# A change to a kernel

A Trainium2 kernel in raw Bass. Each change is traced through the code before it is run; then its result is given, and at the end why.

## The inputs

From the reference program:

~~~python
kernel_name = 'mk_sandwich_d2_jaxref_r8_f2f84b'
~~~

The reference program's inputs, by name, type and shape:

~~~text
L0_attn_x: float32 [4, 512, 256]
L0_attn_W_qkv: float32 [256, 768]
L0_attn_b_qkv: float32 [768]
L0_attn_W_out: float32 [256, 256]
L0_attn_b_out: float32 [256]
L0_ffn_Wr: float32 [32, 256]
L0_ffn_br: float32 [32]
L0_ffn_W1: float32 [32, 128, 256]
L0_ffn_W2: float32 [32, 256, 128]
L0_ffn_Ws1: float32 [256, 256]
L0_ffn_Ws2: float32 [256, 256]
L1_attn_W_attn: float32 [256, 768]
L1_attn_W_proj: float32 [256, 256]
L1_attn_lambda_q1: float32 [256]
L1_attn_lambda_k1: float32 [256]
L1_attn_lambda_q2: float32 [256]
L1_attn_lambda_k2: float32 [256]
L1_ffn_ln_w: float32 [256]
L1_ffn_ff_ln_w: float32 [256]
L1_ffn_wq: float32 [256, 2048]
L1_ffn_wk: float32 [256, 512]
L1_ffn_wv: float32 [256, 512]
L1_ffn_wo: float32 [2048, 256]
L1_ffn_gate_w: float32 [256, 8]
L1_ffn_w1: float32 [8, 256, 896]
L1_ffn_w3: float32 [8, 256, 896]
L1_ffn_w2: float32 [8, 896, 256]
~~~

## The kernel

This version passes the check below. Parts that the changes do not touch are left out, as marked.

~~~python
from contextlib import ExitStack
import concourse.bass as bass
from concourse import mybir
F32 = mybir.dt.float32
F32R = mybir.dt.float32r
BF16 = mybir.dt.bfloat16
U32 = mybir.dt.uint32
I32 = mybir.dt.int32
ALU = mybir.AluOpType
ACT = mybir.ActivationFunctionType
AX = mybir.AxisListType
P = 128
B, S, D = 4, 512, 256
KT = D // P
NQ = S // P
# ... lines 16 to 30 left out
class Core:
    def __init__(self, nc, ctx):
# ... lines 33 to 35 left out
        self.identb = self.sb("identb", [P, P], BF16)
        self.causal = self.sb("causal", [P, P], BF16)
        self.mhalf = self.sb("mhalf", [P, NQ], F32)
        self.bank = [ctx.enter_context(nc.psum_tensor(f"bank{i}", [P, 512], F32)) for i in range(8)]
    def sb(self, name, shape, dt):
        return self.ctx.enter_context(self.nc.sbuf_tensor(name, shape, dt))
# ... lines 42 to 50 left out
def hold(eng, spare):
    eng.sem_inc(spare, 1)
class Norm:
    def __init__(self, c, ctx, name):
        nc = c.nc
        def sb(n, shape):
            return ctx.enter_context(nc.sbuf_tensor(f"{name}_{n}", shape, F32))
# ... lines 58 to 91 left out
def load_constants(c, a, iota, before):
    nc = c.nc
    x_in, mask_in, cast = c.sem("x_in"), c.sem("mask_in"), c.sem("cast")
    with ExitStack() as ctx:
        mask = ctx.enter_context(nc.sbuf_tensor("mask", [P, P], F32))
        block = nc.Block()
        with block:
            @block.sync
            def _(sp):
                sp.dma_start(c.ident[:, :], a["ident"]).then_inc(mask_in, 16)
                sp.dma_start(mask[:, :], a["causal"]).then_inc(mask_in, 16)
# ... lines 103 to 107 left out
            def _(v):
                v.wait_ge(mask_in, 64)
                nc.vector.tensor_copy(c.identb[:, :], c.ident[:, :]).then_inc(cast, 1)
                nc.vector.tensor_copy(c.causal[:, :], mask[:, :]).then_inc(cast, 1)
# ... lines 112 to 114 left out
def narrow_projection(c, name, w_qk, w_v, b_qk, b_v, lambdas, q_parts, k_parts, vals):
    nc = c.nc
    with ExitStack() as ctx:
        def sb(n, shape, dt=F32):
            return ctx.enter_context(nc.sbuf_tensor(f"{name}_{n}", shape, dt))
# ... lines 120 to 136 left out
        tr, ps, pv = c.bank[0:2], c.bank[2:6], c.bank[6:8]
# ... lines 138 to 143 left out
        with block:
            @block.sync
            def _(sp):
                sp.sem_inc(parts_free, 1)
# ... lines 148 to 155 left out
                with sp.Fori(0, B) as b:
# ... lines 157 to 161 left out
                    sp.sem_inc(parts_free, 1)
# ... lines 163 to 223 left out
            @block.scalar
            def _(a):
                if lambdas is not None:
                    a.wait_ge(lam_sem, 2)
                    nc.scalar.activation(lam_ex[:, 2:4], lam_ex[:, 0:2], ACT.Exp).then_inc(lam_exp, 1)
                def keep_hT(b):
                    for k in range(KT):
                        a.wait_ge(tr_done, b * KT + k + 3)
                        if k == 0:
                            a.wait_ge(v_done, b * 2 + 2)
                        nc.scalar.copy(hT[:, k, :], tr[k][:, :]).then_inc(hT_ready, 1)
                def group(b, last):
                    for cc in range(4):
                        if cc == 0:
                            a.wait_ge(parts_free, b + 1)
                        a.wait_ge(xp_ready, b * 4 + cc + 5)
                        nc.scalar.copy(parts[:, cc, 0, :], xp[:, cc, :]).then_inc(hi_ready, 1)
                    if not last:
                        keep_hT(b + 1)
                    for cc in range(4):
                        a.wait_ge(r1_ready, b * 4 + cc + 1)
                        nc.scalar.copy(parts[:, cc, 1, :], r1[:, cc, :]).then_inc(mid_ready, 1)
                keep_hT(0)
                with a.Fori(0, B - 1) as b:
                    group(b, False)
                group(B - 1, True)
            @block.tensor
            def _(pe):
                def turn(b):
                    for k in range(KT):
                        for q in range(NQ):
                            if k == 0:
                                pe.wait_ge(h_ready, b * NQ + q + 1)
                            mm = nc.tensor.transpose(tr[k][:, q * P:(q + 1) * P], h[:, q, k * P:(k + 1) * P], c.ident[:, :])
                        mm.then_inc(tr_done, 1)
                def group(b, last):
                    pe.wait_ge(hT_ready, b * KT + KT)
                    for cc in range(4):
                        pe.wait_ge(xp_ready, b * 4 + cc + 1)
                        for k in range(KT):
                            mm = nc.tensor.matmul(ps[cc][:, :], wqk[:, k, cc * P:(cc + 1) * P], hT[:, k, :],
                                                  start=(k == 0), stop=(k == KT - 1))
                        mm.then_inc(qk_done, 1)
                    for q in range(NQ):
                        if q % 2 == 0:
                            pe.wait_ge(v_kept, b * 4 + q + 2)
                        for k in range(KT):
                            mm = nc.tensor.matmul(pv[q // 2][:, (q % 2) * D:(q % 2 + 1) * D], hT[:, k, q * P:(q + 1) * P],
                                                  wv[:, k, :], start=(k == 0), stop=(k == KT - 1))
                        if q % 2:
                            mm.then_inc(v_done, 1)
                    if not last:
                        turn(b + 1)
                pe.sem_inc(tr_done, KT)
                pe.sem_inc(v_done, 2)
                pe.sem_inc(xp_ready, 4)
                pe.sem_inc(v_kept, 4)
                pe.wait_ge(w_in, 16 * n_w)
                turn(0)
                with pe.Fori(0, B - 1) as b:
                    group(b, False)
                group(B - 1, True)
def grouped_attention(c, name, q_src, k_src, vals, out):
    nc = c.nc
    width = [(qt + 1) * P for qt in range(NQ)]
    STEPS = B * H
    PRODUCTS = [(0, 0), (0, 1), (1, 0)]
    with ExitStack() as ctx:
        def sb(n, shape, d=F32):
            return ctx.enter_context(nc.sbuf_tensor(f"{name}_{n}", shape, d))
        def sem(n):
            return c.sem(f"{name}_{n}")
        qs = [sb(f"q{s}", [P, 4, S]) for s in range(2)]
        ks = [sb(f"k{s}", [P, 1, S]) for s in range(2)]
        probs = [sb(f"probs{i}", [P, NQ, S]) for i in range(2)]
        pT = [[sb(f"pT{i}_{part}", [P, NQ, S], F32R) for part in ("high", "low")] for i in range(2)]
        vq = [[sb(f"v{i}_{part}", [P, NQ, GD], F32R) for part in ("high", "low")] for i in range(2)]
        nmax, rsum, rinv = sb("nmax", [P, 8, NQ]), sb("rsum", [P, 8, NQ]), sb("rinv", [P, 8, NQ])
        o_slot = [sb(f"o{i}", [P, S]) for i in range(2)]
        loaded = [sem("loaded0"), sem("loaded1")]
# ... lines 304 to 316 stand in the diff
            def _(sp):
                def load_quad(quad, s):
                    for dst, src in ((qs[s], q_src), (ks[s], k_src)):
                        sp.dma_start(dst[:, :, :], src[bass.ds(quad, 1), :, :, :].rearrange("a p u s -> p (a u) s")
                                     ).then_inc(loaded[s], 16)
                def store(n, j):
                    sp.wait_ge(o_ready, n + 3)
                    sp.dma_start(out[bass.ds(n, 1), :, :].rearrange("a p s -> p (a s)"), o_slot[j % 2][:, :]).then_inc(o_free[j % 2], 16)
                for s in range(2):
                    load_quad(s, s)
                    sp.sem_inc(o_free[s], 16)
                with sp.Fori(1, 8) as m:
                    for j in range(8):
                        store(8 * m + (j - 8), j)
                        if j in (2, 6):
                            s = j // 4
                            sp.wait_ge(scores_done, 32 * m + (16 * s - 16))
                            load_quad(2 * m + s, s)
                for j in range(8):
                    store(56 + j, j)
                for i in range(2):
# ... lines 338 to 353 stand in the diff
                    for i, (x, y) in enumerate(PRODUCTS):
                        mm = nc.tensor.matmul(obank[j % 2][:, kt * P:S], vq[s][x][:, kt, :], pT[j % 2][y][:, kt, kt * P:S],
                                              start=(kt == 0 and i == 0), stop=(kt == NQ - 1 and i == 2))
                    if kt == NQ - 1:
                        mm.then_inc(pv_done, 1)
                def step(m, j, following, before):
                    n = 8 * m + j
                    for qt in range(NQ):
                        if qt < NQ - 1:
# ... lines 363 to 371 stand in the diff
                            scores(*following, qt)
                        if before and qt:
# ... lines 374 to 383 stand in the diff
                    for j in range(8):
                        step(m, j, back(m, j, -1), back(m, j, 1))
                for j in range(8):
                    step(7, j, (7, j + 1) if j < 7 else None, back(7, j, 1))
                for kt in range(NQ):
                    values(7, 7, kt)
            @block.scalar
# ... lines 391 to 398 stand in the diff
                    hold(a, spare)
                    nc.scalar.copy(vq[s][0][:, :, :], vals[:, bass.ds(quad, 1), :, :].rearrange("p a k d -> p (a k) d")).then_inc(v_high, 1)
                def step(m, j, first, last):
                    n = 8 * m + j
                    for qt in range(NQ):
                        a.wait_ge(turned, NQ * n + qt + 1)
                        nc.scalar.copy(by_key(pT[j % 2][0], qt), turned_tile(qt)).then_inc(high_ready, 1)
                        if qt == 0:
                            a.wait_ge(rinv_ready, NQ * n + NQ)
                            tile = probs[j % 2][:, NQ - 1, :]
# ... lines 409 to 414 stand in the diff
                        high_values(2 * m + 2, 0, 8 * m + 4)
                high_values(0, 0, None)
                for qt in range(NQ):
                    exponentials(0, 0, qt)
                for j in range(8):
                    step(0, j, True, False)
                with a.Fori(1, 7) as m:
                    for j in range(8):
# ... lines 423 to 428 stand in the diff
                    for j in range(8):
                        for qt in range(NQ - 1):
                            g.wait_ge(rinv_ready, NQ * (8 * m + j) + qt + 1)
                            hold(g, spare)
                            tile = probs[j % 2][:, qt, 0:width[qt]]
                            g.tensor_scalar(tile, tile, rinv[:, j, qt:qt + 1], None, ALU.mult).then_inc(scaled, 1)
            @block.vector
# ... lines 436 to 442 stand in the diff
                    nc.vector.reciprocal(rinv[:, j, qt:qt + 1], rsum[:, j, qt:qt + 1]).then_inc(rinv_ready, 1)
                def low_values(quad, s):
# ... lines 445 to 454 stand in the diff
                            negated_max(*back(m, j, -1), qt)
                        v.wait_ge(high_ready, NQ * (8 * m + j) + qt + 1)
                        nc.vector.tensor_tensor(by_key(pT[j % 2][1], qt), turned_tile(qt), by_key(pT[j % 2][0], qt),
# ... lines 458 to 465 stand in the diff
                        low_values(2 * m + 2, 0)
                for qt in range(NQ):
                    negated_max(0, 0, qt)
                for qt in range(NQ):
                    reciprocal(0, 0, qt)
                low_values(0, 0)
                for j in range(8):
                    step(0, j, True, False)
                with v.Fori(1, 7) as m:
                    for j in range(8):
# ... lines 476 to 483 stand in the diff
    HEADS = B * H
    VW = 32
    def keys(qt):
        return (qt + 1) * P if causal else S
    def first_query(kt):
        return kt * P if causal else 0
    with ExitStack() as ctx:
        def sb(n, shape, d=F32):
            return ctx.enter_context(nc.sbuf_tensor(f"{name}_{n}", shape, d))
        def sem(n):
            return c.sem(f"{name}_{n}")
        qs = [sb(f"q{s}", [P, 4, S], BF16) for s in range(4)]
        ks = [sb(f"k{s}", [P, 4, S], BF16) for s in range(4)]
        probs = [sb(f"probs{i}", [P, NQ, S]) for i in range(2)]
        nmax = sb("nmax", [P, 8, NQ])
        rest = sb("rest", [P, 8, NQ])
        mparts = sb("mparts", [P, NQ, P], BF16)
        mT = [sb(f"mT{i}", [P, S], BF16) for i in range(2)]
        vq = [sb(f"vq{i}", [P, 4, NQ, VW]) for i in range(4)]
        pick_f = sb("pick_f", [P, 8])
        pick = sb("pick", [P, 8, P], BF16)
        oT = sb("oT", [P, S])
        rinv = sb("rinv", [P, NQ, 4])
        loaded = [sem(f"loaded{s}") for s in range(4)]
        rows_done, max_ready, split, max_turned, mT_ready = (
            sem(n) for n in ("rows", "max", "split", "max_turned", "mT"))
        cols_done, exp_done, pv_done, quad_done, oT_ready, o_turned, rinv_ready, o_ready, pick_ready = (
            sem(n) for n in ("cols", "exp", "pv", "quad", "oT", "o_turned", "rinv", "o", "pick"))
        spare, zeroed, held = sem("carry"), sem("zeroed"), sem("held")
        cbank, rbank, obank, mbank = c.bank[0:2], c.bank[2:4], c.bank[4:6], c.bank[6]
        def in_turn(b, h):
            return b + h // H, h % H
        block = nc.Block()
        with block:
            @block.sync
            def _(sp):
                def load_quad(quad, s):
                    for j in range(8):
                        for dst, src, part in ((qs[s], q_parts, Q_PART[j]), (ks[s], k_parts, K_PART[j])):
                            sp.dma_start(dst[16 * j:16 * (j + 1), :, :],
                                         src[part, bass.ds(quad, 1), :, :].rearrange("a (u d) s -> d (a u) s", d=HD)
                                         ).then_inc(loaded[s], 16)
                for s in range(4):
                    load_quad(s, s)
                with sp.Fori(1, B) as b:
                    for s in range(4):
                        sp.wait_ge(cols_done, b * (NQ * H) + (4 * NQ * (s + 1) - NQ * H))
                        load_quad(4 * b + s, s)
            @block.tensor
            def _(pe):
                def rows(b, h, qt):
                    s, u, w = h // 4, h % 4, keys(qt)
                    if u == 0 and qt == 0:
                        pe.wait_ge(loaded[s], (b + 1) * 256)
                    pe.wait_ge(max_ready, NQ * (H * b + h) + qt + 1)
                    mm = nc.tensor.matmul(rbank[qt % 2][:, 0:w], qs[s][:, u, qt * P:(qt + 1) * P], ks[s][:, u, 0:w],
                                          start=True, stop=not causal)
                    if causal:
                        mm = nc.tensor.matmul(rbank[qt % 2][:, w - P:w], c.identb[:, :], c.causal[:, :], start=False, stop=True)
                    mm.then_inc(rows_done, 1)
                def turn_maxima():
                    for qt in range(NQ):
                        mm = nc.tensor.matmul(mbank[:, qt * P:(qt + 1) * P], mparts[:, qt, :], c.identb[:, :],
                                              start=True, stop=True)
                    mm.then_inc(max_turned, 1)
                def cols(b, h, kt):
                    s, u, g, lo = h // 4, h % 4, h // 8, first_query(kt)
                    if h % 8 == 0 and kt == 0:
                        pe.wait_ge(mT_ready, 2 * b + g + 1)
                    dst = cbank[kt % 2]
                    nc.tensor.matmul(dst[:, lo:S], ks[s][:, u, kt * P:(kt + 1) * P], qs[s][:, u, lo:S], start=True, stop=False)
                    if causal:
                        nc.tensor.matmul(dst[:, lo:lo + P], c.causal[:, :], c.identb[:, :], start=False, stop=False)
                    nc.tensor.matmul(dst[:, lo:S], pick[:, h % 8, :], mT[g][:, lo:S], start=False, stop=True
                                     ).then_inc(cols_done, 1)
                def values(b, h, kt):
                    u, lo = h % 4, first_query(kt)
                    if u == 0 and kt == 0:
                        pe.wait_ge(held, 4 * b + h // 4 + 1)
                        pe.wait_ge(o_ready, 4 * b + h // 4 + 1)
                    mm = nc.tensor.matmul(obank[h // 4 % 2][VW * u:VW * (u + 1), lo:S], vq[h // 4][:, u, kt, :], probs[h % 2][:, kt, lo:S],
                                          start=(kt == 0), stop=(kt == NQ - 1))
                    if kt == NQ - 1:
                        mm.then_inc(pv_done, 1)
                def turn_quad(b, quad):
                    pe.wait_ge(oT_ready, 4 * b + quad + 1)
                    for qt in range(NQ):
                        mm = nc.tensor.transpose(obank[quad % 2][:, qt * P:(qt + 1) * P], oT[:, qt * P:(qt + 1) * P], c.ident[:, :])
                    mm.then_inc(o_turned, 1)
                def step(b, h, last):
                    for kt in range(NQ):
                        pe.wait_ge(exp_done, NQ * (H * b + h) + kt + 1)
                        if not (last and h == H - 1 and kt >= 2):
                            cols(*in_turn(b, h + (kt + 2) // NQ), (kt + 2) % NQ)
                        if not (last and h + LEAD >= H):
                            rows(*in_turn(b, h + LEAD), kt)
                        values(b, h, kt)
                        if h % 4 == 0 and h and kt == 1:
                            turn_quad(b, h // 4 - 1)
                        if h % 8 == 6 and kt == 3 and not (last and h == H - 2):
# ... lines 584 to 587 left out
                pe.sem_inc(max_ready, 2)
                pe.sem_inc(o_ready, 2)
                pe.sem_inc(max_turned, 1)
# ... lines 591 to 604 left out
            def _(a):
                def keep_maxima(b, g):
                    a.wait_ge(max_turned, 2 * b + g + 2)
                    nc.scalar.copy(mT[g][:, :], mbank[:, :]).then_inc(mT_ready, 1)
                def step(b, h, last):
                    for kt in range(NQ):
                        a.wait_ge(cols_done, NQ * (H * b + h) + kt + 1)
                        if kt == 0:
                            a.wait_ge(pv_done, H * b + h + 1)
                        lo = first_query(kt)
                        nc.scalar.activation(probs[h % 2][:, kt, lo:S], cbank[kt % 2][:, lo:S], ACT.Exp).then_inc(exp_done, 1)
                        if h % 8 == 7 and kt == 0 and not (last and h == H - 1):
                            keep_maxima(*((b, 1) if h < 8 else (b + 1, 0)))
                a.sem_inc(pv_done, 2)
# ... lines 619 to 625 left out
            def _(g):
# ... lines 627 to 632 left out
                def split_maxima(n):
# ... lines 634 to 636 left out
                    g.tensor_copy(part(0), nmax[:, :, :]).then_inc(split, 1)
                    g.wait_ge(split, n * 4 + 1)
                    g.tensor_tensor(rest[:, :, :], nmax[:, :, :], part(0), ALU.subtract).then_inc(split, 1)
# ... lines 640 to 644 left out
                def hold_values(b, quad):
                    g.wait_ge(pv_done, H * b + (1 if quad < 2 else 4))
# ... lines 647 to 654 left out
            def _(v):
                def maxima(b, h, qt, first=False):
                    if h % 8 == 0 and qt == 0 and not first:
                        v.wait_ge(split, 8 * b + 4 * (h // 8) - 2)
                    v.wait_ge(rows_done, NQ * (H * b + h) + qt + 1)
                    nc.vector.tensor_reduce(nmax[:, h % 8, qt:qt + 1], rbank[qt % 2][:, 0:keys(qt)], AX.X, ALU.max,
                                            negate=True).then_inc(max_ready, 1)
                def keep_quad(b, quad):
                    v.wait_ge(pv_done, H * b + 4 * quad + 6)
                    nc.vector.tensor_copy(oT[:, :], obank[quad % 2][:, :]).then_inc(oT_ready, 1)
                def divide_quad(b, quad):
                    v.wait_ge(o_turned, 4 * b + quad + 1)
                    o = obank[quad % 2][:, :].rearrange("p (q u w) -> p q u w", q=NQ, w=VW)
# ... lines 668 to 670 left out
                    nc.vector.tensor_tensor(dst,
                                            o[:, :, :, 0:HD], rinv[:, :, :].unsqueeze(3).to_broadcast([P, NQ, 4, HD]),
                                            ALU.mult).then_inc(o_ready, 1)
# ... lines 674 to 685 left out
                nc.vector.tensor_reduce(pick_f[:, :], c.ident[:, 0:24].rearrange("p (t j) -> p j t", t=3), AX.X,
# ... lines 687 to 697 left out
def narrow_output(c, name, attended, w_out, bias, factor):
    nc = c.nc
    with ExitStack() as ctx:
        def sb(n, shape):
            return ctx.enter_context(nc.sbuf_tensor(f"{name}_{n}", shape, F32))
# ... lines 703 to 708 left out
        w_in, o_ready, tr_done, oT_ready, y_done, y_ready, t_ready, x_ready, spare = (
            sem(n) for n in ("w_in", "o_ready", "tr_done", "oT_ready", "y_done", "y_ready", "t_ready", "x_ready", "spare"))
        tr, py = c.bank[0:2], c.bank[2:4]
        n_w = 1 + (bias is not None)
        block = nc.Block()
        with block:
# ... lines 715 to 720 left out
            def _(g):
                def keep_o(b):
                    g.wait_ge(tr_done, b * KT + KT)
                    hold(g, spare)
                    g.tensor_copy(o[:, :, :], attended[:, bass.ds(b * NQ, NQ), :]).then_inc(o_ready, 1)
# ... lines 726 to 731 left out
            def _(pe):
                def turn(b):
                    pe.wait_ge(o_ready, b + 1)
# ... lines 735 to 749 left out
                pe.sem_inc(tr_done, KT)
                pe.sem_inc(y_done, 2)
                pe.sem_inc(y_ready, 2)
# ... lines 753 to 790 left out
def router_input(c, name, src, rms, col_scale, w_router, bias, n_experts, hT_all, h_all, logits,
                 h_slots=None):
    nc = c.nc
    with ExitStack() as ctx:
        def sb(n, shape):
            return ctx.enter_context(nc.sbuf_tensor(f"{name}_{n}", shape, F32))
# ... lines 797 to 808 left out
        tr, pl = c.bank[0:2], c.bank[2]
        n_w = 1 + (bias is not None) + (col_scale is not None)
        block = nc.Block()
        with block:
# ... lines 813 to 848 left out
            def _(g):
                g.sem_inc(kept, kept_per)
# ... lines 851 to 861 left out
            def _(a):
                with a.Fori(0, B) as b:
                    for k in range(KT):
# ... lines 865 to 868 left out
                        if col_scale is None:
                            nc.scalar.copy(hT[:, k, :], tr[k][:, :]).then_inc(hT_ready, 1)
# ... lines 871 to 873 left out
            def _(pe):
                pe.sem_inc(tr_done, KT)
                pe.sem_inc(lg_done, 1)
# ... lines 877 to 897 left out
def sigmoid_gates(c, name, logits, iota, gates):
    nc = c.nc
    KG, EG = 4, E0 // G0
    with ExitStack() as ctx:
        def sb(n, shape, dt=F32):
            return ctx.enter_context(nc.sbuf_tensor(f"{name}_{n}", shape, dt))
# ... lines 904 to 912 left out
        with block:
            @block.scalar
            def _(a):
                nc.scalar.activation(ex[:, :, :], logits[:, :, :], ACT.Exp, scale=-1.0).then_inc(ex_ready, 1)
            @block.vector
            def _(v):
                nv = nc.vector
                link = Chain(v, step).link
                def top8(scores):
                    for t in range(NT):
                        ins = nv.max(top[:, t, :], scores[:, t, :])
                    link(ins)
                    for t in range(NT):
                        ins = nv.max_index(idx[:, t, :], top[:, t, :], scores[:, t, :])
                    link(ins)
                    link(nv.tensor_copy(idxf[:, :, :], idx[:, :, :]))
                def among(out, n, k):
# ... lines 930 to 932 left out
                    link(nv.tensor_reduce(out, e, AX.X, ALU.add))
# ... lines 934 to 937 left out
                for i, (x, y, op) in enumerate(((0, 1, ALU.max), (0, 1, ALU.min), (2, 3, ALU.max), (2, 3, ALU.min))):
# ... lines 939 to 952 left out
                link(nv.tensor_reduce(den[:, 0, :], sel[:, :, :], AX.X, ALU.add))
# ... lines 954 to 957 left out
def relu2_experts(c, name, hT, gates, w, acc):
# ... lines 959 to 962 left out
    with ExitStack() as ctx:
        def sb(n, shape, dt=F32):
            return ctx.enter_context(nc.sbuf_tensor(f"{name}_{n}", shape, dt))
# ... lines 966 to 975 left out
        ph, py = c.bank[0:4], c.bank[4:8]
# ... lines 977 to 979 left out
        with block:
# ... lines 981 to 993 left out
            def _(pe):
# ... lines 995 to 1005 left out
                def down(p, u, s):
# ... lines 1007 to 1009 left out
                    for q in range(NQ):
                        for n, (x, y) in enumerate(PRODUCTS):
# ... lines 1012 to 1028 left out
            def _(a):
                def split_weights(p, s, count, first=False):
                    a.wait_ge(loaded[s], 16 * count)
                    if not first:
                        a.wait_ge(y_done, 8 * p - 7)
                    nc.scalar.copy(wp[s][0][:, :, :], ws[s][:, :, :]).then_inc(w_high, 1)
                def unit(p, u):
# ... lines 1036 to 1038 left out
                    nc.scalar.copy(ap[0][:, u % 4, :], act[:, u % 4, :]).then_inc(act_high, 1)
                split_weights(0, 0, 1, True)
                for g in range(B):
                    for k in range(KT):
                        nc.scalar.copy(hp[0][:, k, g * S:(g + 1) * S], hT[:, k, g * S:(g + 1) * S]).then_inc(h_high, 1)
# ... lines 1044 to 1069 left out
            def _(v):
# ... lines 1071 to 1087 left out
                v.sem_inc(acc_done, 2 * NQ)
# ... lines 1089 to 1131 left out
def grouped_projection(c, name, a, z, vals, q_dram, k_dram):
# ... lines 1133 to 1135 left out
    with ExitStack() as ctx:
        def sb(n, shape):
            return ctx.enter_context(nc.sbuf_tensor(f"{name}_{n}", shape, F32))
# ... lines 1139 to 1149 left out
        tr, ps, pv = c.bank[0:2], c.bank[2:6], c.bank[6:8]
        block = nc.Block()
        with block:
            @block.sync
            def _(sp):
                sp.sem_inc(rot_free, 1)
# ... lines 1156 to 1158 left out
                with sp.Fori(0, B) as b:
# ... lines 1160 to 1167 left out
                    sp.sem_inc(rot_free, 1)
# ... lines 1169 to 1190 left out
            def _(g):
                g.sem_inc(rot_ready, 2)
# ... lines 1193 to 1201 left out
            def _(s):
                s.wait_ge(w_in, 64)
                with s.Fori(0, B) as b:
# ... lines 1205 to 1208 left out
                    for q in range(NQ):
                        s.wait_ge(v_done, b * NQ + (q + 1))
                        hold(s, spare)
                        nc.scalar.copy(vals[:, bass.ds(b * KVH, KVH), q, :],
                                       pv[q % 2][:, :].rearrange("p (g d) -> p g d", d=GD)).then_inc(v_kept, 1)
            @block.tensor
            def _(pe):
                pe.sem_inc(tr_done, KT)
                pe.sem_inc(qk_done, NC)
# ... lines 1218 to 1240 left out
def grouped_output(c, name, o_dram, w_out, z):
    nc = c.nc
    with ExitStack() as ctx:
        def sb(n, shape):
            return ctx.enter_context(nc.sbuf_tensor(f"{name}_{n}", shape, F32))
# ... lines 1246 to 1251 left out
        py = c.bank[0:4]
        block = nc.Block()
        with block:
# ... lines 1255 to 1267 left out
            def _(pe):
                pe.sem_inc(z_ready, NQ)
# ... lines 1270 to 1286 left out
def two_highest(c, name, logits, iota, eq, pair):
    nc = c.nc
    K = 2
    with ExitStack() as ctx:
        def sb(n, shape, dt=F32):
            return ctx.enter_context(nc.sbuf_tensor(f"{name}_{n}", shape, dt))
# ... lines 1293 to 1296 left out
        with block:
            @block.scalar
            def _(a):
                a.wait_ge(diff_ready, 1)
                nc.scalar.activation(ex[:, :], diff[:, :], ACT.Exp).then_inc(ex_ready, 1)
# ... lines 1302 to 1319 left out
def routed_slots(c, name, eq, before, iota, pos, block_expert):
    nc = c.nc
    with ExitStack() as ctx:
        def sb(n, shape, dt=F32):
            return ctx.enter_context(nc.sbuf_tensor(f"{name}_{n}", shape, dt))
# ... lines 1325 to 1332 left out
        rank, tile_total = c.bank[0], c.bank[1]
        block = nc.Block()
        with block:
# ... lines 1336 to 1346 left out
            def _(v):
                nv = nc.vector
                link = Chain(v, step).link
                nv.tensor_reduce(chosen[:, :, :], eq[:, :, :, :], AX.X, ALU.add).then_inc(chosen_ready, 1)
# ... lines 1351 to 1354 left out
                for i, d in enumerate((1, 2, 4, 8)):
# ... lines 1356 to 1362 left out
                link(nv.tensor_reduce(nb[:, :], above[:, :, :], AX.X, ALU.add))
                blocks = nb
                for i, d in enumerate((1, 2, 4)):
# ... lines 1366 to 1369 left out
                first = off[1]
                link(nv.tensor_tensor(first[:, :], blocks[:, :], nb[:, :], ALU.subtract))
# ... lines 1372 to 1374 left out
                link(nv.tensor_scalar(off[0][:, :], first[:, :], float(SLOTS), None, ALU.mult))
                link(nv.tensor_tensor(base[:, :, :], base[:, :, :], off[0][:, :].unsqueeze(1).to_broadcast([P, NT, E1]), ALU.add))
                for k in range(2):
                    link(nv.tensor_tensor(prod[:, :, :], base[:, :, :], eq[:, :, :, k], ALU.mult))
                    link(nv.tensor_reduce(posf[:, k, :], prod[:, :, :], AX.X, ALU.add))
                    link(nv.tensor_copy(pos[k][:, :], posf[:, k, :]))
                link(nv.tensor_tensor(cmp[:, :, :], first[:, :].unsqueeze(1).to_broadcast([P, BLOCKS, E1]),
                                      iota[:, 0:BLOCKS].unsqueeze(2).to_broadcast([P, BLOCKS, E1]), ALU.is_le))
                link(nv.tensor_reduce(eb[:, :], cmp[:, :, :], AX.X, ALU.add))
# ... lines 1384 to 1397 left out
def swiglu_blocks(c, name, h_slots, y_slots, w, col_scale, block_expert):
# ... lines 1399 to 1403 left out
    with ExitStack() as ctx:
        def sb(n, shape):
            return ctx.enter_context(nc.sbuf_tensor(f"{name}_{n}", shape, F32))
# ... lines 1407 to 1417 left out
        ph, py, tr = c.bank[0:4], c.bank[4:6], c.bank[6]
        block = nc.Block()
        with block:
            @block.sync
            def _(sp):
# ... lines 1423 to 1429 left out
                for s in range(2):
                    sp.sem_inc(y_free[s], 16)
# ... lines 1432 to 1511 left out
def combine(c, name, y_slots, pos, pair, z):
    nc = c.nc
    with ExitStack() as ctx:
        def sb(n, shape):
            return ctx.enter_context(nc.sbuf_tensor(f"{name}_{n}", shape, F32))
# ... lines 1517 to 1548 left out
def build(nc, a, out):
    with ExitStack() as ctx:
        c = Core(nc, ctx)
        iota = c.sb("iota", [P, E0], F32)
        before = c.sb("before", [P, P], F32)
# ... lines 1554 to 1556 left out
        with ExitStack() as stage:
# ... lines 1558 to 1560 left out
            narrow_attention(c, "a_att", q_parts, k_parts, vals, attended, causal=True)
            narrow_output(c, "a_out", attended, a["a_wout"], a["a_bout"], 1.0)
        c.end_stage()
        with ExitStack() as stage:
            def sb(n, shape):
                return stage.enter_context(nc.sbuf_tensor(n, shape, F32))
# ... lines 1567 to 1572 left out
        with ExitStack() as stage:
# ... lines 1574 to 1577 left out
            narrow_attention(c, "c_att", q_parts, k_parts, vals, attended, causal=False)
# ... lines 1579 to 1590 left out
        with ExitStack() as stage:
            def sb(n, shape):
                return stage.enter_context(nc.sbuf_tensor(n, shape, F32))
# ... lines 1594 to 1614 left out
def laid_out(i):
# ... lines 1616 to 1636 left out
    return {
# ... lines 1638 to 1643 left out
        "causal": np.where(r[None, :] <= r[:, None], 0.0, -1e38).astype(np.float32),
# ... lines 1645 to 1669 left out
~~~

## The check

Each version is built for the chip and then run in the instruction-level simulator with its race detector on. The run must end, and the outputs must be finite and agree with the reference within bounds. A version can fail by a data race, a semaphore race, a deadlock, NaN or inf, wrong values, a read of memory that it has not written, or a refusal by the build. The simulator fills memory that was never written with NaN and refuses most reads of bytes that still belong to an earlier tile.

## Change 1, to the kernel above

~~~diff
--- before.py
+++ after.py
@@ -304,13 +304,14 @@
         o_free = [sem("o_free0"), sem("o_free1")]
         scores_done, max_ready, exp_done, scaled, turned, high_ready, low_ready, v_high, v_low, pv_done, o_ready, rinv_ready, last_scaled, spare = (
             sem(n) for n in ("scores", "max", "exp", "scaled", "turned", "high", "low", "v_high", "v_low", "pv", "o", "rinv", "last_scaled", "carry"))
-        sbank, tbank, obank = c.bank[0:4], c.bank[4:6], c.bank[6:8]
+        stile, ttile = ([c.bank[3 * i + k][:, 0:width[qt]] for qt, k in enumerate((0, 1, 0, 2))] for i in range(2))
+        obank = c.bank[6:8]
         def back(m, j, d):
             return m + (j - d) // 8, (j - d) % 8
         def by_key(t, qt):
             return t[:, 0:qt + 1, qt * P:(qt + 1) * P]
         def turned_tile(qt):
-            return tbank[qt % 2][:, 0:width[qt]].rearrange("p (k q) -> p k q", q=P)
+            return ttile[qt].rearrange("p (k q) -> p k q", q=P)
         block = nc.Block()
         with block:
             @block.sync
@@ -338,16 +339,20 @@
                     sp.wait_ge(o_free[i], 16 * (STEPS // 2 + 1))
             @block.tensor
             def _(pe):
-                def scores(m, j, qt):
+                def scores(m, j, qt, first=False):
                     s, u, w = j // 4, j % 4, width[qt]
                     if u == 0 and qt == 0:
                         pe.wait_ge(loaded[s], (m + 1) * 32)
-                    nc.tensor.matmul(sbank[qt][:, 0:w], qs[s][:, u, qt * P:(qt + 1) * P], ks[s][:, 0, 0:w], start=True, stop=False)
-                    nc.tensor.matmul(sbank[qt][:, w - P:w], c.identb[:, :], c.causal[:, :], start=False, stop=True).then_inc(scores_done, 1)
+                    if qt == 0 and not first:
+                        pe.wait_ge(exp_done, NQ * (8 * m + j) - 1)
+                    if qt == 2:
+                        pe.wait_ge(exp_done, NQ * (8 * m + j) + 1)
+                    nc.tensor.matmul(stile[qt], qs[s][:, u, qt * P:(qt + 1) * P], ks[s][:, 0, 0:w], start=True, stop=False)
+                    nc.tensor.matmul(stile[qt][:, w - P:w], c.identb[:, :], c.causal[:, :], start=False, stop=True).then_inc(scores_done, 1)
                 def values(m, j, kt):
                     n, s = 8 * m + j, j // 4
                     if kt == 0:
-                        pe.wait_ge(low_ready, NQ * n + NQ + 2)
+                        pe.wait_ge(low_ready, NQ * n + NQ + 4)
                         pe.wait_ge(o_ready, n + 1)
                         if j % 4 == 0:
                             pe.wait_ge(v_low, 2 * m + s + 1)
@@ -363,9 +368,9 @@
                             pe.wait_ge(scaled, (NQ - 1) * n + qt + 1)
                         else:
                             pe.wait_ge(last_scaled, n + 1)
-                        pe.wait_ge(low_ready, NQ * n + qt + 1)
+                        pe.wait_ge(low_ready, NQ * n + (3, 2, 5, 4)[qt])
                         for kt in range(qt + 1):
-                            mm = nc.tensor.transpose(tbank[qt % 2][:, kt * P:(kt + 1) * P],
+                            mm = nc.tensor.transpose(ttile[qt][:, kt * P:(kt + 1) * P],
                                                      probs[j % 2][:, qt, kt * P:(kt + 1) * P], c.ident[:, :])
                         mm.then_inc(turned, 1)
                         if following:
@@ -374,10 +379,10 @@
                             values(*before, qt - 1)
                     if before:
                         values(*before, NQ - 1)
-                pe.sem_inc(low_ready, 2)
+                pe.sem_inc(low_ready, NQ)
                 pe.sem_inc(o_ready, 2)
                 for qt in range(NQ):
-                    scores(0, 0, qt)
+                    scores(0, 0, qt, True)
                 for j in range(8):
                     step(0, j, back(0, j, -1), (0, j - 1) if j else None)
                 with pe.Fori(1, 7) as m:
@@ -391,8 +396,12 @@
             def _(a):
                 def exponentials(m, j, qt):
                     a.wait_ge(max_ready, NQ * (8 * m + j) + qt + 1)
-                    nc.scalar.activation(probs[j % 2][:, qt, 0:width[qt]], sbank[qt][:, 0:width[qt]], ACT.Exp,
+                    nc.scalar.activation(probs[j % 2][:, qt, 0:width[qt]], stile[qt], ACT.Exp,
                                          bias=nmax[:, j, qt:qt + 1], accum_out=rsum[:, j, qt:qt + 1]).then_inc(exp_done, 1)
+                def keep(m, j):
+                    a.wait_ge(pv_done, 8 * m + j + 1)
+                    a.wait_ge(o_free[j % 2], 16 * (4 * m + j // 2 + 1))
+                    nc.scalar.copy(o_slot[j % 2][:, :], obank[j % 2][:, :]).then_inc(o_ready, 1)
                 def high_values(quad, s, used):
                     if used is not None:
                         a.wait_ge(pv_done, used)
@@ -409,6 +418,8 @@
                             nc.scalar.activation(tile, tile, ACT.Copy, scale=rinv[:, j, NQ - 1:NQ]).then_inc(last_scaled, 1)
                         if not (last and j == 7):
                             exponentials(*back(m, j, -1), qt)
+                        if qt == 0 and not (first and j < 2):
+                            keep(*back(m, j, 2))
                     if j == 1:
                         high_values(2 * m + 1, 1, None if first else 8 * m)
                     if j == 5 and not last:
@@ -423,6 +434,8 @@
                         step(m, j, False, False)
                 for j in range(8):
                     step(7, j, False, True)
+                keep(7, 6)
+                keep(7, 7)
             @block.gpsimd
             def _(g):
                 with g.Fori(0, STEPS // 8) as m:
@@ -436,7 +449,7 @@
             def _(v):
                 def negated_max(m, j, qt):
                     v.wait_ge(scores_done, NQ * (8 * m + j) + qt + 1)
-                    nc.vector.tensor_reduce(nmax[:, j, qt:qt + 1], sbank[qt][:, 0:width[qt]], AX.X, ALU.max,
+                    nc.vector.tensor_reduce(nmax[:, j, qt:qt + 1], stile[qt], AX.X, ALU.max,
                                             negate=True).then_inc(max_ready, 1)
                 def reciprocal(m, j, qt):
                     v.wait_ge(exp_done, NQ * (8 * m + j) + qt + 1)
@@ -445,10 +458,6 @@
                     v.wait_ge(v_high, quad + 1)
                     nc.vector.tensor_tensor(vq[s][1][:, :, :], vals[:, bass.ds(quad, 1), :, :].rearrange("p a k d -> p (a k) d"),
                                             vq[s][0][:, :, :], ALU.subtract).then_inc(v_low, 1)
-                def keep(m, j):
-                    v.wait_ge(pv_done, 8 * m + j + 1)
-                    v.wait_ge(o_free[j % 2], 16 * (4 * m + j // 2 + 1))
-                    nc.vector.tensor_copy(o_slot[j % 2][:, :], obank[j % 2][:, :]).then_inc(o_ready, 1)
                 def step(m, j, first, last):
                     for qt in range(NQ):
                         if not (last and j == 7):
@@ -458,8 +467,6 @@
                                                 ALU.subtract).then_inc(low_ready, 1)
                         if not (last and j == 7):
                             reciprocal(*back(m, j, -1), qt)
-                        if qt == 0 and not (first and j < 2):
-                            keep(*back(m, j, 2))
                     if j == 1:
                         low_values(2 * m + 1, 1)
                     if j == 5 and not last:
@@ -476,8 +483,6 @@
                         step(m, j, False, False)
                 for j in range(8):
                     step(7, j, False, True)
-                keep(7, 6)
-                keep(7, 7)
 def narrow_attention(c, name, q_parts, k_parts, vals, out, causal):
     nc = c.nc
     LEAD = 10
~~~

### Trace

1. The diff, hunk by hunk.
- Hunk 1: `sbank`/`tbank` become `stile` (qt 0..3 in banks 0,1,0,2) and `ttile` (banks 3,4,3,5). `obank` stays in banks 6,7, and `turned_tile` reads `ttile[qt]`.
- Hunk 2: `scores` gains `first` and two `exp_done` waits. `values` waits for `low_ready` at +4 instead of +2.
- Hunk 3: the transposes' `low_ready` wait becomes 4n+(3,2,5,4)[qt], and they write `ttile[qt]`.
- Hunk 4: `low_ready` is seeded with 4, and the prologue calls `scores(0, 0, qt, True)`.
- Hunks 5 to 7: the exponential reads `stile`. `keep` moves to ScalarE, after the exponential at qt 0, with two tail calls.
- Hunks 8 to 11: the maximum reads `stile`, and VectorE loses `keep`.

2. Names and operands. The old names occurred in `turned_tile`, `scores`, the transposes, `exponentials` and `negated_max`, and all five are replaced. `stile[qt][:, w - P:w]` slices an access pattern, as `o[:, :, :, 0:HD]` does in the narrow attention. The widths 128, 256, 384 and 512 fp32 fit in one 2 KiB bank. `nc.scalar.copy` from fp32 PSUM to fp32 SBUF is legal for ScalarE.

3. Score bank 0: can qt 2 overwrite qt 0 while it is still read? Let n = 8m+j. `scores(n,2)` waits for `exp_done` 4n+1, which is the exponential of (n,0). That instruction waits for `max_ready` 4n+1, so VectorE's read is over too. Going back, `scores(n,0)` waits for 4n-1 = 4(n-1)+3, the exponential of (n-1,2). For n=1 that is 3, and for n=63 it is 251. Only (0,0) is exempt, and it has no predecessor. Both reuses of bank 0 are ordered.

4. Score banks 1 and 2 have no new wait. `scores(n+1,1)` follows the transposes of (n,1) on TensorE, which waited for `scaled` 3n+2. GpSimd raises that after `rinv_ready` 4n+2, and VectorE raises that after `exp_done` 4n+2. For qt 3, `last_scaled` n+1 follows `rinv_ready` 4n+4 and so the exponential of (n,3). Both chains reach the last reader.

5. The accumulate bits in shared bank 0. The first matmul has `start=True` over the full tile, and the causal one accumulates on its last 128 columns. The Trainium skill's PSUM page says a starting matmul clears the bank's bits in the quadrants it writes. Does that hurt qt 0's group? It was closed and consumed under step 3, and the two matmuls of each tile are adjacent on TensorE, so no group is open.

6. Turned tiles. With the seed of 4, low(n,qt) brings `low_ready` to 4n+qt+5.
- qt 0 waits for 4n+3: low(n-1,2), the last user of bank 3.
- qt 1 waits for 4n+2: low(n-1,1), bank 4.
- qt 2 waits for 4n+5: low(n,0), bank 3 again.
- qt 3 waits for 4n+4: low(n-1,3), bank 5.

Low comes after the ScalarE copy by `v.wait_ge(high_ready, ...)`, so both readers are finished. For n=0 the values 3, 2 and 4 are met by the seed, and 5 needs low(0,0). `values` needs 4n+8, which is low(n,3). The arithmetic is exact.

7. Can the prologue stall? `scores(0,0,2)` needs `exp_done` 1. ScalarE runs `high_values(0, 0, None)`, which has no `pv_done` wait, and then the exponential of (0,0), which needs VectorE's first maximum, itself needing `scores_done` 1. TensorE has already issued that score, so the wait is met.

8. Does a middle step n stall?
- TensorE qt 0: the transposes need low(n-1,2). `scores(n+1,0)` needs the exponential of (n,2), issued in ScalarE step n-1 from scores already written in TensorE step n-1.
- qt 1: `values(n-1,0)` needs low(n-1,3), whose VectorE predecessors are maximum (n,3), already scored, and `high_ready`. It also needs `o_ready` n, which is 2 plus the n-2 keeps up to keep(n-3), done in ScalarE step n-1.
- qt 2: the transposes need low(n,0), which needs the copy of turned (n,0) and maximum (n+1,0), both enabled at qt 0. `scores(n+1,2)` needs the exponential of (n+1,0), behind `rinv_ready` 4n+4. That reciprocal is VectorE's step n-1, qt 3, after an exponential of ScalarE step n-1.
- qt 3 needs `last_scaled` n+1, set before that same exponential.

No edge points forward.

9. Could the moved `keep` block ScalarE? In step n it keeps n-2 and needs `pv_done` n-1. Those products finish in TensorE step n-1, before turned (n,0). The `o_free` wait needs store n-4, whose `o_ready` is n-1 = 2+(n-3), given by keep(n-4). Between stores, sync waits for `scores_done` 32m-16 or 32m, old enough at those points: for m=1, j=6 it wants 32, after store 6, whose keep is in step 8, when more scores than that exist. The queue does not close a cycle.

10. The ends. Steps 0 and 1 skip `keep`, and `values(0)` and `values(1)` live on the seed of 2. `values(63)` needs `o_ready` 64, which is 2+62, with keep(61) in ScalarE step 63. Then `keep(7, 6)` and `keep(7, 7)` bring it to 66, which store 63 wants. Increment and wait totals agree.

11. Output banks and `o_slot`. `values(n)` starts in `obank[n%2]` only after `o_ready` n+1, so after keep(n-2). Meanwhile `values(n-1)` uses the other bank, so ScalarE and TensorE do not collide there. `o_slot` is rewritten only after its store's completion, via `o_free`.

12. The waits VectorE lost were `pv_done` and `o_free`. Did a VectorE write lean on them? The low half of `pT[n%2]` was read by `values(n-2)`. Low(n,0) waits for `high_ready`, hence turned (n,0), issued behind those products, and the TensorE page says matmuls complete in program order. The low `vq` write waits for `v_high`, whose ScalarE copy waited for `pv_done`. Reuse of `nmax` and `rinv` is eight steps apart, behind the same chains. The removed waits carried nothing alone.

13. Semaphores. `exp_done` is raised by ScalarE alone. `low_ready` mixes TensorE's seed, placed before any score, with later VectorE increments that depend on TensorE's output. `o_ready` has a like order, now with ScalarE after `pv_done`. No threshold can be met by an alternative increment.

14. Weighing. No fault was found. The riskiest new access is score tile 2 overwriting tile 0 in bank 0, closed by `pe.wait_ge(exp_done, NQ * (8 * m + j) + 1)`. Next is its transpose twin in bank 3, closed by the 5 in `(3, 2, 5, 4)[qt]`. The forecast is that the version should pass.

Verdict before the run: it passes the check (chance of passing: 91 in 100).

### Result

The version passed the check.

## Why change 1 passed

A near version failed with a data race:

~~~text
PsumBankConflict: PSUM bank conflict (core 0): DVE READ(bank0) and the earlier PE WRITE(bank0) both use PSUM bank 0, partitions 0-31, and nothing orders them: the earlier instruction is PE instruction #5814 and engine DVE is only synchronized with PE instructions through #5810.
Prior Instruction I-10069 :  PE Matmult out=[dt.float32@bank0_set+384:[[512, 128], [1, 128]]] in=[dt.bfloat16@causal_set:[[128, 128], [1, 128]], dt.bfloat16@identb_set:[[128, 128], [1, 128]]] start_tensor_calc=False stop_tensor_calc=True tile_size=(128, 128) tile_position=(0, 0)  update:S[d_att_scores]++1
[cut]
~~~

From that version to this one:

~~~diff
--- before.py
+++ after.py
@@ -305,6 +305,5 @@
         scores_done, max_ready, exp_done, scaled, turned, high_ready, low_ready, v_high, v_low, pv_done, o_ready, rinv_ready, last_scaled, spare = (
             sem(n) for n in ("scores", "max", "exp", "scaled", "turned", "high", "low", "v_high", "v_low", "pv", "o", "rinv", "last_scaled", "carry"))
-        place = [(0, 0), (1, 0), (0, P), (2, 0)]
-        stile, ttile = ([c.bank[3 * i + k][:, lo:lo + width[qt]] for qt, (k, lo) in enumerate(place)] for i in range(2))
+        stile, ttile = ([c.bank[3 * i + k][:, 0:width[qt]] for qt, k in enumerate((0, 1, 0, 2))] for i in range(2))
         obank = c.bank[6:8]
         def back(m, j, d):
@@ -341,8 +340,12 @@
             @block.tensor
             def _(pe):
-                def scores(m, j, qt):
+                def scores(m, j, qt, first=False):
                     s, u, w = j // 4, j % 4, width[qt]
                     if u == 0 and qt == 0:
                         pe.wait_ge(loaded[s], (m + 1) * 32)
+                    if qt == 0 and not first:
+                        pe.wait_ge(exp_done, NQ * (8 * m + j) - 1)
+                    if qt == 2:
+                        pe.wait_ge(exp_done, NQ * (8 * m + j) + 1)
                     nc.tensor.matmul(stile[qt], qs[s][:, u, qt * P:(qt + 1) * P], ks[s][:, 0, 0:w], start=True, stop=False)
                     nc.tensor.matmul(stile[qt][:, w - P:w], c.identb[:, :], c.causal[:, :], start=False, stop=True).then_inc(scores_done, 1)
@@ -366,5 +369,5 @@
                         else:
                             pe.wait_ge(last_scaled, n + 1)
-                        pe.wait_ge(low_ready, NQ * n + qt + 1)
+                        pe.wait_ge(low_ready, NQ * n + (3, 2, 5, 4)[qt])
                         for kt in range(qt + 1):
                             mm = nc.tensor.transpose(ttile[qt][:, kt * P:(kt + 1) * P],
@@ -380,5 +383,5 @@
                 pe.sem_inc(o_ready, 2)
                 for qt in range(NQ):
-                    scores(0, 0, qt)
+                    scores(0, 0, qt, True)
                 for j in range(8):
                     step(0, j, back(0, j, -1), (0, j - 1) if j else None)
~~~

It holds because each reuse of a shared bank waits for the last reader. The riskiest place is bank 0, which holds score tiles 0 and 2. `pe.wait_ge(exp_done, NQ * (8 * m + j) + 1)` delays tile 2's matmuls until tile 0's exponential is done. That exponential waits for `max_ready`, so VectorE's read is over too. `NQ * (8 * m + j) - 1` guards the next tile 0 against tile 2's readers.

The near version gave the two tiles disjoint columns through `place` and had neither wait. The message names a causal matmul writing `bank0_set+384`. That is tile 2's last block: offset 128 plus 256. VectorE is ordered only through #5810, the write is #5814, and two matmuls per score tile fit tile 0 ending at #5810. The reader, which is not printed, is likely tile 0's maximum.

The rule, from the message and the Trainium skill's PSUM page, is that two engines must be ordered per bank and quadrant; disjoint columns do not help.

Bank 3 has a twin. The old `NQ * n + qt + 1` gives 4n+3 for qt 2, which after the seed of 4 is low(n-1,2). It leaves low(n,0)'s read of turned tile 0 unordered (not run). The 5 in `(3, 2, 5, 4)[qt]` demands low(n,0).

On a chip. No chip run of this version is shown, and a pass in the simulator leaves that open.

The trace in hindsight. The forecast was right. Step 3 decided it: 4n+1 and 4n-1 recount to the exponentials of (n,0) and (n-1,2). Step 6 does the same for bank 3: low(n,qt) brings `low_ready` to 4n+qt+5, so the waits name low(n-1,2), low(n-1,1), low(n,0) and low(n-1,3).

One phrase is too broad. Step 12's "whose ScalarE copy waited for `pv_done`" is untrue for quads 0 and 1, where `used` is `None`; those fill fresh slots, so its conclusion stands.

The pass settles, for the simulator, the stall doubts of steps 7 to 9 and the moved `keep` of steps 10 to 12. No step rested on left-out lines.

To carry over. When a change puts two tiles in one PSUM bank and quadrant, check that each write is ordered against the other tile's readers on every engine, even if their columns are disjoint; then recount the wait values against the seeds.
